# A change to a kernel

A Trainium2 kernel in raw Bass. Each change is traced through the code before it is run; then its result is given, and at the end why.

## The inputs

From the reference program:

~~~python
kernel_name = 'mk_flamingo_gated_d1_seqx_r8_79acd5'
~~~

The reference program's inputs, by name, type and shape:

~~~text
x: float32 [2, 512, 128]
ctx_1024: float32 [2, 154, 128]
g_xattn: float32 [1]
g_ffn: float32 [1]
L0_xattn_Wq: float32 [128, 128]
L0_xattn_Wk: float32 [128, 128]
L0_xattn_Wv: float32 [128, 128]
L0_xattn_Wo: float32 [128, 128]
L0_ffn_Wr: float32 [128, 8]
L0_ffn_W1: float32 [8, 128, 512]
L0_ffn_b1: float32 [8, 512]
L0_ffn_W2: float32 [8, 512, 128]
L0_ffn_b2: float32 [8, 128]
~~~

## The kernel

This version passes the check below. Parts that the changes do not touch are left out, as marked.

~~~python
from contextlib import ExitStack
import concourse.bass as bass
from concourse import mybir
F32 = mybir.dt.float32
F32R = mybir.dt.float32r
BF16 = mybir.dt.bfloat16
F16 = mybir.dt.float16
U32 = mybir.dt.uint32
ALU = mybir.AluOpType
ACT = mybir.ActivationFunctionType
AX = mybir.AxisListType
P = 128
B, S, D = 2, 512, 128
C = 154
H, HD = 16, 8
T = B * S
NT = T // P
QT = S // P
C1 = C - P
CP = P + 32
Q1 = S - P
E, F = 8, 512
FC = F // P
TOPK = 2
CAP = max(1, int(T * 1.25 / E))
SLOTS = TOPK * CAP
ST = -(-SLOTS // P)
LAST = SLOTS - (ST - 1) * P
ROW = 132
SCALE = float(HD) ** -0.5
NEG = -1e30
EPS = 1e-5
FAR = 8192.0
NG = 4 * B
VW = 32
SPLIT_FIRST = 4
ON_CHIP = 2
PRODUCTS = ((0, 0), (0, 1), (1, 0))
def groups_of_heads(qt):
    if qt == 0:
        return [(4 * n, 4, P) for n in range(4)]
    return [(0, 3, C), (3, 3, C), (6, 3, C), (9, 3, C), (12, 2, C), (14, 2, C)]
def build(nc, x, ctxT, gx, gf, wqT, wkT, wvT, woT, wr, w1, b1T, w2, b2T, out):
    with ExitStack() as stack:
        def sb(name, shape, dt=F32):
            return stack.enter_context(nc.sbuf_tensor(name, shape, dt))
        def psum(name, shape, dt=F32):
            return stack.enter_context(nc.psum_tensor(name, shape, dt))
        def sem(name):
            return stack.enter_context(nc.semaphore(name))
        slots = nc.dram_tensor("slots", (E * SLOTS, ROW), F32, kind="Internal").ap()
        results = nc.dram_tensor("results", (TOPK * T, D), F32, kind="Internal").ap()
        X = sb("X", [P, NT, D])
        CT = sb("CT", [P, B, P + 4 * 32])
        WQ, WK, WV, WO = (sb(n, [P, D]) for n in ("WQ", "WK", "WV", "WO"))
        WR = sb("WR", [P, E])
        W1 = sb("W1", [P, 2, F])
# ... lines 58 to 60 left out
        G = sb("G", [P, 2])
# ... lines 62 to 76 left out
        base = sb("base", [P, TOPK, E])
# ... lines 78 to 104 left out
        p0_all = sb("p0_all", [P, 2 * 4 * S])
# ... lines 106 to 117 left out
        x1 = X
# ... lines 119 to 121 left out
        WOT = wo_wr[:, 0:D]
        WRC = wo_wr[:, D:D + E]
        WOR = sb("WOR", [P, E])
# ... lines 125 to 130 left out
        onehot = sb("onehot", [P, NT, TOPK, E], BF16)
        diff = sb("diff", [P, NT])
        ediff = sb("ediff", [P, NT])
        weight = sb("weight", [P, NT, TOPK])
# ... lines 135 to 139 left out
        xs = parts_all[:, :].bitcast(F32).rearrange("p (e n r) -> p e n r", e=E, n=ST)
# ... lines 141 to 147 left out
        def sel(e, t):
            return sel_first[:, e, t, :] if t < QT else sel_last[:, e, t - QT, :]
# ... lines 150 to 153 left out
        w2_low = sb("w2_low", [P, SPLIT_FIRST, 2, FC, D], F32R)
        w2_high = q_pack_all[:, 0:(E - SPLIT_FIRST) * 2 * FC * D].rearrange(
            "p (e w c d) -> p e w c d", e=E - SPLIT_FIRST, w=2, c=FC)
        def gathered(e):
            return ((sc1, av)[e] if e < ON_CHIP else turn[e % 2])[:, 0:SLOTS]
        def w1_whole(e):
            return W1[:, e % 2] if e < SPLIT_FIRST else w_late[:, e - SPLIT_FIRST, 0]
        def w2_whole(e):
            return W2[:, e % 2] if e < SPLIT_FIRST else w_late[:, e - SPLIT_FIRST, 1].rearrange(
                "p (c d) -> p c d", c=FC)
        def w2_part(e):
            return w2_low[:, e] if e < SPLIT_FIRST else w2_high[:, e - SPLIT_FIRST]
        y = p1[:, :, :].rearrange("p t (n d) -> p t n d", d=D)
        gelu_first = sb("gelu_first", [P, 1])
        yT = sb("yT", [P, 2, ST * P])
        result_of = sb("result_of", [P, E, ST], U32)
        yk = xn_all[:, :].rearrange("p (n k d) -> p n k d", k=TOPK, n=NT)
        fin = X
        sc = psum("sc", [P, 4, 512])
        sc1 = psum("sc1", [P, 512])
        av = psum("av", [P, 512])
        turn = [psum(f"turn{n}", [P, 512]) for n in range(2)]
        x_in = [sem(f"x_in{b}") for b in range(B)]
        ctx_in, ctx_rep, wk_in, wv_in, wq_in, wo_in, small_in = (
            sem(n) for n in ("ctx_in", "ctx_rep", "wk_in", "wv_in", "wq_in", "wo_in", "small_in"))
        w_in = [sem(f"w_in{e}") for e in range(E)]
        pool_step = sem("pool_step")
        zero_ready = sem("zero_ready")
        consts1, consts2, consts3 = sem("consts1"), sem("consts2"), sem("consts3")
        laid = sem("laid")
        vec_step = sem("vec_step")
        var_ready, rstd_ready, xn_ready = sem("var_ready"), sem("rstd_ready"), sem("xn_ready")
        kv_ps, kT_ready, v_ready = (sem(n) for n in ("kv_ps", "kT_ready", "v_ready"))
        minus_ready, k_packed_ps, k_packed = sem("minus_ready"), sem("k_packed_ps"), sem("k_packed")
        q_packed_ps, q_packed = sem("q_packed_ps"), sem("q_packed")
        kT_split, kTr_first, kTr_ready, k_ready = sem("kT_split"), sem("kTr_first"), sem("kTr_ready"), sem("k_ready")
        xnT_ps, xnT_ready, q_ps, q_high, q_ready = (
# ... lines 191 to 198 left out
        cleared, zeroed = sem("cleared"), sem("zeroed")
        gate_ready = sem("gate_ready")
        rows_ready = sem("rows_ready")
        onehot_ready, slot_ready = sem("onehot_ready"), sem("slot_ready")
        centre_ready, router_ready = sem("centre_ready"), sem("router_ready")
        diff_ready, ediff_ready = sem("diff_ready"), sem("ediff_ready")
        sent = sem("sent")
        shift_ready = sem("shift_ready")
        sel_ready, rows_high, rows_split = sem("sel_ready"), sem("rows_high"), sem("rows_split")
        xs_in = [sem(f"xs_in{e}") for e in range(E)]
        xsT_high = sem("xsT_high")
        xsT_ps, xsT_ready = sem("xsT_ps"), sem("xsT_ready")
        h_ps, h_ready, h_split = sem("h_ps"), sem("h_ready"), sem("h_split")
        yT_ps, yT_ready, y_ps, y_ready = sem("yT_ps"), sem("yT_ready"), sem("y_ps"), sem("y_ready")
        back = [sem(f"back{n}") for n in range(2)]
        padded, result_rows = sem("padded"), sem("result_rows")
        yk_in = [sem(f"yk_in{n}") for n in range(4)]
        weights_ready, second_ready = sem("weights_ready"), sem("second_ready")
        fin_ready, stored = sem("fin_ready"), sem("stored")
        x_d = x.rearrange("(n p) d -> p n d", p=P)
        out_d = out.rearrange("(n p) d -> p n d", p=P)
        res_d = results.rearrange("(n p k) d -> p n (k d)", p=P, k=TOPK)
        blocks = ((0, QT), (QT, NT))
        NPIECES = 4
        BESIDE = [(6, 0, 1), (7, 0, 3)]
        BEHIND = [(5, 0, 0), (6, 0, 2)]
        ROUTER = {2: "weights", 4: "rows"}
        maxima_todo = [(b, qt, *h) for b in range(B) for i in range(4) for qt in range(QT)
                       for h in groups_of_heads(qt) if h[0] // 4 == i]
        shares = (7, 8, 6, 6, 6, 5, 5, 1)
        maxima_first = maxima_todo[:shares[0]]
        FIRST_HEADS = 6
        def maxima_beside(g, n):
            todo = maxima_todo[sum(shares[:g + 1]):sum(shares[:g + 2])]
            cut = (0, 1, 2, 3, 4, 5, None) if g else (0, 1, 2, 4, 5, 6, None)
            return todo[cut[n]:cut[n + 1]]
        turns = shares[0] * ["maximum"] + [("pack", 0)]
# ... lines 236 to 244 left out
        def fold_use(g):
            return sum(t[0] != "pack" for t in turns[:turns.index(("fold", g)) + 1])
        block = stack.enter_context(nc.Block())
        @block.sync
        def _(sp):
            sp.dma_start(X[:, 0:QT, :], x_d[:, 0:QT, :]).then_inc(x_in[0], 16)
            sp.dma_start(CT[:, :, 0:C], ctxT[:, :, 0:C]).then_inc(ctx_in, 16)
            sp.dma_start(CT[:, :, C:CP], ctxT[:, :, 0:CP - C]).then_inc(ctx_in, 16)
            sp.dma_start(X[:, QT:NT, :], x_d[:, QT:NT, :]).then_inc(x_in[1], 16)
            sp.dma_start(WV[:, :], wvT).then_inc(wv_in, 16)
            sp.wait_ge(zero_ready, 1)
            sp.dma_start(slots.rearrange("(p n) r -> p n r", p=P),
                         slot0[:, :].unsqueeze(1).to_broadcast([P, E * SLOTS // P, ROW])).then_inc(laid, 16)
            sp.dma_start(results.rearrange("(p n) d -> p n d", p=P),
                         zeros[:, :].unsqueeze(1).to_broadcast([P, TOPK * T // P, D])).then_inc(laid, 16)
            sp.dma_start(G[:, 0:1], gx.partition_broadcast(P)).then_inc(small_in, 16)
            sp.dma_start(G[:, 1:2], gf.partition_broadcast(P)).then_inc(small_in, 16)
            sp.dma_start(WR[:, :], wr).then_inc(small_in, 16)
            sp.dma_start(B1[:, :, :], b1T).then_inc(small_in, 16)
            sp.dma_start(WO[:, :], woT).then_inc(wo_in, 16)
            sp.dma_start(B2[:, :], b2T).then_inc(wo_in, 16)
            for e in range(E):
                if 2 <= e < SPLIT_FIRST:
                    sp.wait_ge(w_split, e - 1)
                if e == SPLIT_FIRST:
                    sp.wait_ge(pv_done, NG - 1)
                if e == SPLIT_FIRST + 2:
                    sp.wait_ge(pv_done, NG)
                sp.dma_start(w1_whole(e), w1[e]).then_inc(w_in[e], 16)
                sp.dma_start(w2_whole(e), w2[e].rearrange("(c p) d -> p c d", p=P)).then_inc(w_in[e], 16)
            sp.wait_ge(sent, 16 * NT * TOPK)
            sp.wait_ge(xsT_ps, ON_CHIP)
            for e in (ON_CHIP, *range(ON_CHIP), *range(ON_CHIP + 1, E)):
                r = slice(0, ROW) if e >= ON_CHIP else slice(D, ROW)
                full = slots[e * SLOTS:e * SLOTS + (ST - 1) * P, r].rearrange("(n p) r -> p n r", p=P)
                sp.dma_start(xs[:, e, 0:ST - 1, r], full).then_inc(xs_in[e], 16)
                sp.dma_start(xs[0:LAST, e, ST - 1, r],
                             slots[e * SLOTS + (ST - 1) * P:(e + 1) * SLOTS, r]).then_inc(xs_in[e], 16)
            for n in range(2):
                sp.wait_ge(back[n], 16 * E // 2 * ST)
            n = NT // NPIECES
            for c in range(NPIECES):
                sp.dma_start(yk[:, n * c:n * c + n].rearrange("p n k d -> p n (k d)"),
                             res_d[:, n * c:n * c + n, :]).then_inc(yk_in[c], 16)
            for c in range(NPIECES):
                sp.wait_ge(fin_ready, c + 1)
                sp.dma_start(out_d[:, n * c:n * c + n, :], fin[:, n * c:n * c + n, :]).then_inc(stored, 16)
            sp.wait_ge(stored, 16 * NPIECES)
        @block.gpsimd
        def _(pool):
            steps = [0]
            def step(ins):
                steps[0] += 1
                ins.then_inc(pool_step, 1)
                pool.wait_ge(pool_step, steps[0])
            pool.memset(zeros[:, :], 0.0)
            step(pool.memset(slot0[:, :], 0.0))
            step(pool.memset(slot0[:, D:D + 1], FAR))
# ... lines 303 to 309 left out
            pool.affine_select(out=head_mask[:, :, :], in_=head_mask[:, :, :], compare_op=ALU.is_ge,
                               fill=0.0, base=HD - 1, pattern=[[HD, 4], [32, 4]],
                               channel_multiplier=-1).then_inc(consts1, 1)
            step(pool.memset(minus_raw[:, :, :], 0.0))
            step(pool.affine_select(out=minus_raw[:, :, :], in_=minus_raw[:, :, :], compare_op=ALU.not_equal,
                                    fill=-1.0, base=-3 * HD, pattern=[[-32, 4], [-1, 2]],
                                    channel_multiplier=1))
            def packing(dst, part_of):
                for pair, part in enumerate(part_of):
                    m = dst[:, part, :, :, pair, :]
                    last = pool.affine_select(out=m, in_=m, compare_op=ALU.not_equal, fill=1.0, base=0,
                                              pattern=[[-HD, 4], [-32, 4], [-1, HD]], channel_multiplier=1)
                return last
            def root(tiles, n):
                pool.wait_ge(var_ready, n)
                nc.gpsimd.tensor_tensor(rstd[:, slice(*tiles)], mean_var[:, slice(*tiles), 1],
                                        half[:, slice(*tiles)], ALU.pow).then_inc(rstd_ready, 1)
# ... lines 327 to 340 left out
            def keys_for_max(b, h0):
                pool.tensor_tensor(kTr[:, b, h0:H],
                                   kT_part[:, 0, b, 0:C].unsqueeze(1).to_broadcast([P, H - h0, C]),
                                   head_mask[:, :, :].rearrange("p i j -> p (i j)")[:, h0:H].unsqueeze(2)
                                   .to_broadcast([P, H - h0, C]), ALU.mult).then_inc(kTr_ready, 1)
            pool.wait_ge(kT_split, 1)
            keys_for_max(0, FIRST_HEADS)
# ... lines 348 to 363 left out
            for b in range(B):
                pool.tensor_tensor(k1[:, b], k_pack[:, :, b, P:CP].unsqueeze(2).to_broadcast([P, 4, 4, 32]),
                                   block_mask[:, :].unsqueeze(1).unsqueeze(3).to_broadcast([P, 4, 4, 32]),
                                   ALU.mult).then_inc(k_ready, 1)
            pool.memset(upto[:, :], 1.0).then_inc(upto_cleared, 1)
            keys_for_max(1, 0)
# ... lines 370 to 382 left out
            pool.iota(rows[:, :, D], pattern=[[TOPK * P, NT]], base=0, channel_multiplier=TOPK,
                      allow_small_or_imprecise_dtypes=True).then_inc(consts3, 1)
            def split_weights(n):
                e = n // 2
                pool.wait_ge(w_in[e], 32)
                w, part = ((w1_whole(e), w1_part[:, e]), (w2_whole(e), w2_part(e)))[n % 2]
                step(pool.tensor_copy(part[:, 0], w))
                last = pool.tensor_tensor(part[:, 1], w, part[:, 0], ALU.subtract)
                if n % 2:
                    last.then_inc(w_split, 1)
            def later_keys(g):
                pool.wait_ge(sc_free, 3 * g + 2)
                m = p0[:, g % 2, :, 0:P]
                pool.affine_select(out=m, in_=m, compare_op=ALU.is_ge, fill=0.0, base=0,
                                   pattern=[[0, 4], [1, P]], channel_multiplier=-1).then_inc(masked, 1)
            for g in range(NG):
                if g == 7:
                    root(blocks[0], 3)
                later_keys(g)
                if g < SPLIT_FIRST:
                    split_weights(2 * g)
                    split_weights(2 * g + 1)
            pool.wait_ge(laid, 32)
            pool.wait_ge(consts3, 2)
            def send(k):
                t0, t1 = blocks[k]
                pool.wait_ge(slot_ready, k + 1)
                for c in range(TOPK * t0, TOPK * t1):
                    if c % TOPK == 0:
                        pool.wait_ge(rows_ready, 1 if k == 0 else 2 + c // TOPK - t0)
                    nc.gpsimd.indirect_dma_start(
                        out=slots, out_offset=bass.IndirectOffsetOnAxis(ap=slot_of[:, c:c + 1], axis=0),
                        in_=rows[:, c // TOPK, :], in_offset=None,
                        bounds_check=E * SLOTS - 1, oob_is_err=False).then_inc(sent, 16)
            send(0)
            root(blocks[1], 4)
            send(1)
            for e in range(E):
                pool.wait_ge(result_rows, 2 * e + 2)
                pool.wait_ge(y_ready, e + 1)
                for n in range(ST):
                    m = P if n < ST - 1 else LAST
                    nc.gpsimd.indirect_dma_start(
                        out=results, out_offset=bass.IndirectOffsetOnAxis(ap=result_of[0:m, e, n:n + 1], axis=0),
                        in_=y[0:m, e % 2, n, :], in_offset=None,
                        bounds_check=TOPK * T - 1, oob_is_err=False).then_inc(back[e % 2], 16)
        @block.scalar
        def _(act):
            act.dma_start(WK[:, :], wkT).then_inc(wk_in, 16)
            act.dma_start(WQ[:, :], wqT).then_inc(wq_in, 16)
            def clear(dst, n):
                return act.activation(dst, zeros[:, :].unsqueeze(1).to_broadcast([P, n, D]), ACT.Copy)
            act.wait_ge(zero_ready, 1)
            clear(v_all[:, :], 2 * B * H * VW // D).then_inc(zeroed, 1)
            clear(top[:, :, :, :].rearrange("p t h d -> p (t h d)"), QT * H * 4 * HD // D).then_inc(zeroed, 1)
            act.wait_ge(kv_ps, 1)
            act.activation(kT[:, :, :], sc1[:, 0:B * CP], ACT.Copy).then_inc(kT_ready, 1)
            def turned_rows(b):
                act.wait_ge(xnT_ps, b + 1)
                act.activation(xnT[:, b, :], sc[:, b, :], ACT.Copy).then_inc(xnT_ready, 1)
            def high_queries(b):
                act.wait_ge(q_ps, b + 1)
                act.activation(qT[:, 0, b, :], (sc[:, 2, :], sc1[:, :])[b], ACT.Copy).then_inc(q_high, 1)
            turned_rows(0)
            high_queries(0)
# ... lines 448 to 452 left out
            def place_values():
                act.wait_ge(kv_ps, 2)
                act.wait_ge(zeroed, 1)
                act.activation(v0[:, :, :, 0:HD],
                               av[:, 0:B * D].rearrange("p (b h d) -> p b h d", b=B, h=H),
                               ACT.Copy).then_inc(v_ready, 1)
                for j in range(4):
                    q = slice(32 * j, 32 * j + C1)
                    last_keys = av[q, B * D:2 * B * D].rearrange("p (b j i d) -> p b j i d", b=B, j=4, i=4)
                    act.activation(v1[q, :, :, j, 0:HD], last_keys[:, :, j], ACT.Copy).then_inc(v_ready, 1)
# ... lines 463 to 465 left out
            def pack(g):
                act.wait_ge(q_packed_ps, g + 1)
                act.activation(q_pack[:, g % 4, g // 4, :], turn[turns.index(("pack", g)) % 2][:, :],
                               ACT.Copy).then_inc(q_packed, 1)
# ... lines 470 to 473 left out
            def high_weights(e):
                act.wait_ge(w_in[e], 32)
                act.activation(w1_part[:, e, 0], w1_whole(e), ACT.Copy)
                act.activation(w2_part(e)[:, 0], w2_whole(e), ACT.Copy).then_inc(w_high, 1)
            def copy_values(g):
                act.wait_ge(pv_done, g + 1)
                if g >= 2:
                    act.wait_ge(turn_full, fold_use(g - 2))
                act.activation(oT[:, g % 2, :], av[:, :], ACT.Copy).then_inc(oT_ready, 1)
# ... lines 483 to 497 left out
            def normalised(k):
                act.wait_ge(shift_ready, 1)
                for t in range(*blocks[k]):
                    act.activation(rows[:, t, 0:D], x1[:, t, :], ACT.Identity, bias=shift[:, t:t + 1],
                                   scale=rstd[:, t:t + 1]).then_inc(rows_ready, 1)
            def high_of_rows(k):
                tiles = slice(*blocks[k])
                act.wait_ge(rows_ready, 1 + k * QT)
                act.activation(rows_part[:, 0, tiles, :], rows[:, tiles, 0:D], ACT.Copy).then_inc(rows_high, 1)
            def exp_of_difference(k):
                tiles = slice(*blocks[k])
                act.wait_ge(diff_ready, k + 1)
                act.activation(ediff[:, tiles], diff[:, tiles], ACT.Exp).then_inc(ediff_ready, 1)
# ... lines 511 to 518 left out
            def high_rows(e):
                act.wait_ge(xsT_ps, e + 1)
                if e >= 2:
                    act.wait_ge(h_ps, FC * (e - 1))
                act.activation(xsT[:, e % 2, 0, :], gathered(e), ACT.Copy).then_inc(xsT_high, 1)
            def add_bias(e):
                act.wait_ge(yT_ps, e + 1)
                if e >= 2:
                    act.wait_ge(y_ps, e - 1)
                act.activation(yT[:, e % 2, 0:SLOTS], (sc1, av)[e % 2][:, 0:SLOTS], ACT.Identity,
                               bias=B2[:, e:e + 1]).then_inc(yT_ready, 1)
            act.activation(gelu_first[:, :], G[:, 0:1], ACT.Gelu)
            act.wait_ge(wo_in, 32)
            def hidden(e):
                if e >= 2:
                    act.wait_ge(h_split, 2 * e - 2)
                for c in range(FC):
                    act.wait_ge(h_ps, FC * e + c + 1)
                    act.activation(hT[:, e % 2, c, :], sc[:, c, 0:SLOTS], ACT.Gelu,
                                   bias=B1[:, e, c:c + 1]).then_inc(h_ready, 1)
# ... lines 539 to 559 left out
        def _(pe):
            uses, full = [0], [0]
            occupied = [None, None]
            def bank(reader=None):
                n = uses[0] % 2
                uses[0] += 1
                if occupied[n]:
                    pe.wait_ge(*occupied[n])
                if reader is None:
                    full[0] += 1
                    reader = (turn_free, full[0])
                occupied[n] = reader
                return turn[n]
# ... lines 573 to 575 left out
            def queries(b):
                pe.wait_ge(xnT_ready, b + 1)
                if b:
                    pe.wait_ge(k_packed, 3)
                pe.matmul((sc[:, 2, :], sc1[:, :])[b], WQ[:, :], xnT[:, b, :], start=True,
                          stop=True).then_inc(q_ps, 1)
            def turn_rows(b):
                pe.wait_ge(xn_ready, b + 1)
                for t in range(QT):
                    mm = pe.transpose(sc[:, b, t * P:t * P + P], xn[:, QT * b + t, :], identf[:, :])
                mm.then_inc(xnT_ps, 1)
# ... lines 587 to 592 left out
            def pack_keys(i):
                if i >= 2:
                    pe.wait_ge(k_packed, i - 1)
                for part in range(2):
                    mm = pe.matmul((sc1, av)[i % 2][:, 0:B * CP],
                                   pack_k[:, part, i].rearrange("p j s d -> p (j s d)"),
                                   kT_part[:, part].rearrange("p b k -> p (b k)"), start=(part == 0),
                                   stop=(part == 1))
                mm.then_inc(k_packed_ps, 1)
# ... lines 602 to 618 left out
            def pack_dims(b, i, ps):
                for part in range(2):
                    pe.matmul(ps, pack_q[:, part, i].rearrange("p j s d -> p (j s d)"), qT[:, part, b, :],
                              start=(part == 0), stop=False, skip_group_check=True)
            def pack_maxima(i, ps):
                for t in range(QT):
                    mm = pe.matmul(ps[:, t * P:t * P + P],
                                   top[:, t, 4 * i:4 * i + 4, :].rearrange("p j s -> p (j s)"), identr[:, :],
                                   start=False, stop=True, skip_group_check=True)
                return mm
            def scores(g):
                b, i = divmod(g, 4)
                pe.wait_ge(q_packed, g + 1)
                if g:
                    pe.wait_ge(sc_free, 3 * g - 1)
                for j in range(4):
                    q = slice(32 * j, 32 * j + 32)
                    mm = pe.matmul(sc[:, j, :], k_pack[q, i, b, 0:P], q_pack[q, i, b, :], start=True, stop=True,
                                   skip_group_check=True)
                    if j % 2:
                        mm.then_inc(sc_full, 1)
            def last_scores(g):
                b, i = divmod(g, 4)
                if g:
                    pe.wait_ge(sc_free, 3 * g)
                pe.matmul(sc1[:, 0:Q1], k1[:, b, i].rearrange("p j k -> p (j k)"), q_pack[:, i, b, P:S],
                          start=True, stop=False, skip_group_check=True)
                pe.matmul(sc1[:, 0:32], identb[:, :], mask_k1[:, :], start=False, stop=True,
                          skip_group_check=True).then_inc(sc_full, 1)
            def values(g):
                b, i = divmod(g, 4)
                if g:
                    pe.wait_ge(oT_ready, g)
                pe.wait_ge(sc_free, 3 * g + 3)
                pe.wait_ge(masked, g + 1)
                for j in range(4):
                    pe.matmul(av[32 * j:32 * j + VW, :], v0[:, b, 4 * j + i, :], p0[:, g % 2, j, :],
                              start=True, stop=False, skip_group_check=True)
            def last_values(g):
                b, i = divmod(g, 4)
                pe.matmul(av[:, P:S], v1[:, b, i].rearrange("p j d -> p (j d)"), p1[:, g % 2, :],
                          start=False, stop=True, skip_group_check=True).then_inc(pv_done, 1)
            def fold_parts(g):
                pe.wait_ge(oT_ready, g + 1)
                ps = bank()
                for t in range(QT):
                    mm = pe.transpose(ps[:, t * P:t * P + P], oT[:, g % 2, t * P:t * P + P], identf[:, :])
                mm.then_inc(turn_full, 1)
                use_of["fold", g] = full[0]
            def fill(ps, n):
                for _ in range(n):
                    pe.matmul(ps, identb[:, :], mask_q[:, :, :].rearrange("p h k -> p (h k)"), start=True, stop=True,
                              skip_group_check=True)
# ... lines 672 to 734 left out
            def pack(g):
                b, i = divmod(g, 4)
                ps = bank((q_packed, g + 1))
                pack_dims(b, i, ps[:, :])
                pe.wait_ge(turn_free, use_of["maxima", g])
                pack_maxima(i, ps).then_inc(q_packed_ps, 1)
            def project_values():
                pe.wait_ge(wv_in, 16)
                pe.wait_ge(ctx_rep, B)
                pe.wait_ge(k_packed, 4)
                for b in range(B):
                    pe.matmul(av[:, b * D:b * D + D], CT[:, b, 0:P], WV[:, :], start=(b == 0), stop=True,
                              skip_group_check=True)
                for b in range(B):
                    mm = pe.matmul(av[:, (B + b) * D:(B + b) * D + D], CT[:, b, P:P + 128], WV[:, :],
                                   start=False, stop=True, skip_group_check=True)
                mm.then_inc(kv_ps, 1)
# ... lines 752 to 809 left out
            def gather_on_chip(e, k):
                ps = gathered(e)
                pe.wait_ge(rows_split, k + 1)
                pe.wait_ge(sel_ready, 1 if k == 0 else e + 2)
                if k == 0:
                    pe.wait_ge(sc_free, 3 * NG)
# ... lines 816 to 831 left out
            def gather(e):
                ps = turn[e % 2]
                pe.wait_ge(xs_in[e], 32)
                if e < ON_CHIP + 2:
                    pe.wait_ge(turn_free, full[0])
                else:
                    pe.wait_ge(xsT_ready, e - 1)
                for n in range(ST):
                    m = P if n < ST - 1 else LAST
                    mm = pe.transpose(ps[:, n * P:n * P + m], xs[0:m, e, n, 0:D], identf[0:m, 0:m])
                mm.then_inc(xsT_ps, 1)
            def up(e):
                if e < SPLIT_FIRST:
                    pe.wait_ge(w_split, e + 1)
                else:
                    pe.wait_ge(w_late_split, e - SPLIT_FIRST + 1)
                pe.wait_ge(xsT_ready, e + 1)
                if e == 0:
                    pe.wait_ge(sc_free, 3 * NG)
                for c in range(FC):
                    if e:
                        pe.wait_ge(h_ready, FC * (e - 1) + c + 1)
                    for wp, xp in PRODUCTS:
                        mm = pe.matmul(sc[:, c, 0:SLOTS], w1_part[:, e, wp, c * P:c * P + P],
                                       xsT[:, e % 2, xp, :], start=(wp == xp == 0), stop=(wp == 1))
                    mm.then_inc(h_ps, 1)
            def down(e, chunks=range(FC)):
                ps = (sc1, av)[e % 2][:, 0:SLOTS]
                if e >= 2:
                    pe.wait_ge(y_ready, e - 1)
                for c in chunks:
                    if c % 2 == 0:
                        pe.wait_ge(h_split, 2 * e + c // 2 + 1)
                    for wp, hp in PRODUCTS:
                        mm = pe.matmul(ps, w2_part(e)[:, wp, c, :], hT_part[:, e % 2, hp, c, :],
                                       start=(c == 0 and wp == hp == 0), stop=(c == FC - 1 and wp == 1))
                if chunks[-1] == FC - 1:
                    mm.then_inc(yT_ps, 1)
            def turn_results(e):
                pe.wait_ge(yT_ready, e + 1)
                pe.wait_ge(padded, 1)
                for n in range(ST):
                    mm = pe.transpose((sc1, av)[e % 2][:, n * P:n * P + P], yT[:, e % 2, n * P:n * P + P],
                                      identf[:, :])
                mm.then_inc(y_ps, 1)
# ... lines 877 to 879 left out
            down(0, range(FC // 2))
            up(1)
            down(0, range(FC // 2, FC))
            turn_results(0)
            down(1)
            gather(ON_CHIP)
            turn_results(1)
            for e in range(ON_CHIP, E):
                if e + 1 < E:
                    gather(e + 1)
                up(e)
                if e >= ON_CHIP + 2:
                    turn_results(e - 2)
                if e > ON_CHIP:
                    down(e - 1)
            turn_results(E - 2)
            down(E - 1)
            turn_results(E - 1)
        @block.vector
        def _(dve):
            steps, uses, banks, norms = [0], [0], [0], [0]
            def step(ins):
                steps[0] += 1
                ins.then_inc(vec_step, 1)
                dve.wait_ge(vec_step, steps[0])
            def bank():
                uses[0] += 1
                dve.wait_ge(turn_full, uses[0])
                banks[0] += 1
                return turn[(banks[0] - 1) % 2]
            def pass_bank():
                banks[0] += 1
            def statistics(tiles, src):
                for t in range(*tiles):
                    last = dve.bn_stats(stats[:, t, :], src[:, t, :])
                step(last)
                for t in range(*tiles):
                    last = dve.bn_aggr(mean_var[:, t, :], stats[:, t, :])
                step(last)
                v = mean_var[:, slice(*tiles), 1]
                dve.tensor_scalar(v, v, EPS, None, ALU.add).then_inc(var_ready, 1)
            def layernorm(tiles, src, dst, ready):
                norms[0] += 1
                dve.wait_ge(rstd_ready, norms[0])
                for t in range(*tiles):
                    last = dve.tensor_scalar(dst[:, t, 0:D], src[:, t, :], mean_var[:, t, 0:1],
                                             rstd[:, t:t + 1], ALU.subtract, ALU.mult)
                last.then_inc(ready, 1)
            def maxima(todo):
                for b, qt, h0, nh, keys in todo:
                    ps = bank()
                    dve.tensor_reduce(top[:, qt, h0:h0 + nh, 3 * HD],
                                      ps[:, 0:nh * keys].rearrange("p (h k) -> p h k", h=nh),
                                      AX.X, ALU.max).then_inc(turn_free, 1)
            def normalise(g):
                ps = bank()[:, :].rearrange("p (t j d) -> p t j d", t=QT, j=4)
                step(dve.reciprocal(inv[:, g], ps[:, :, :, HD]))
                dve.tensor_tensor(attn[:, :, g % 4], ps[:, :, :, 0:HD],
                                  inv[:, g].unsqueeze(3).to_broadcast([P, QT, 4, HD]),
                                  ALU.mult).then_inc(turn_free, 1)
            def copy_turned(dst, k):
                t0, t1 = blocks[k]
                ps = bank()
                dve.tensor_copy(dst[:, t0 % QT * P:t0 % QT * P + (t1 - t0) * P],
                                ps[:, 0:(t1 - t0) * P]).then_inc(turn_free, 1)
            def router(part):
                ps = bank()
                if part == "weights":
                    dve.tensor_copy(wo_wr[:, :], ps[:, 0:D + E]).then_inc(turn_free, 1)
                    dve.wait_ge(turn_free, uses[0])
                if part == "rows":
                    dve.tensor_copy(WOR[:, :], ps[:, 0:E])
                    dve.tensor_tensor(given[:, :, :], ps[:, E:E + NT * E].rearrange("p (t e) -> p t e", e=E),
                                      std[:, :].unsqueeze(2).to_broadcast([P, NT, E]),
                                      ALU.mult).then_inc(turn_free, 1)
                    dve.wait_ge(turn_free, uses[0])
                dve.sem_inc(router_ready, 1)
            def add_attention(k):
                tiles = slice(*blocks[k])
                ps = bank()
                dve.scalar_tensor_tensor(x1[:, tiles, :].rearrange("p t d -> p (t d)"),
                                         ps[:, 0:(tiles.stop - tiles.start) * D], gate[:, 0:1],
                                         X[:, tiles, :].rearrange("p t d -> p (t d)"),
                                         ALU.mult, ALU.add).then_inc(turn_free, 1)
            def residual(k):
                add_attention(k)
                dve.wait_ge(turn_free, uses[0])
                statistics(blocks[k], x1)
            def row_logits(k):
                t0, t1 = blocks[k]
                ps = bank()
                dve.wait_ge(gate_ready, 1)
                dve.scalar_tensor_tensor(logits[:, t0:t1, :], ps[:, 0:(t1 - t0) * E].rearrange("p (t e) -> p t e", e=E),
                                         gate[:, 0:1], given[:, t0:t1, :], ALU.mult, ALU.add).then_inc(turn_free, 1)
                dve.wait_ge(turn_free, uses[0])
            def largest(k):
                for t in range(*blocks[k]):
                    last = dve.max(best[:, t, :], logits[:, t, :])
                return last
            def largest_at(k):
                for t in range(*blocks[k]):
                    last = dve.max_index(best_at[:, t, :], best[:, t, :], logits[:, t, :])
                return last
            def chosen_experts(k):
                t0, t1 = blocks[k]
                return dve.tensor_copy(chosen[:, t0:t1, :], best_at[:, t0:t1, 0:TOPK])
            def mark(k):
                t0, t1 = blocks[k]
                n = t1 - t0
                dve.wait_ge(consts3, 2)
                dve.tensor_tensor(onehot[:, t0:t1].rearrange("p t k e -> p (t k) e"),
                                  expert_no[:, :].unsqueeze(1).to_broadcast([P, n * TOPK, E]),
                                  chosen[:, t0:t1, :].rearrange("p t k -> p (t k)").unsqueeze(2)
                                  .to_broadcast([P, n * TOPK, E]), ALU.is_equal).then_inc(onehot_ready, 1)
                dve.tensor_tensor(diff[:, t0:t1], best[:, t0:t1, 1], best[:, t0:t1, 0], ALU.subtract)
            def places_of_experts(k):
                t0, t1 = blocks[k]
                n = t1 - t0
                cols = slice(TOPK * t0, TOPK * t1)
                dve.wait_ge(onehot_ready, k + 1)
                step(dve.tensor_tensor(picked[:, cols, :].rearrange("p (t k) e -> p t (k e)", k=TOPK),
                                       onehot[:, t0:t1].rearrange("p t k e -> p t (k e)"),
                                       base[:, :, :].rearrange("p k e -> p (k e)").unsqueeze(1)
                                       .to_broadcast([P, n, TOPK * E]), ALU.mult))
                step(dve.tensor_reduce(first[:, cols], picked[:, cols, :], AX.X, ALU.add))
            def choose(k):
                row_logits(k)
                step(largest(k))
                step(largest_at(k))
                step(chosen_experts(k))
                mark(k)
                places_of_experts(k)
# ... lines 1012 to 1028 left out
            def select_rows(k, experts):
                dve.wait_ge(slot_ready, k + 1)
                t0, t1 = blocks[k]
                part = (sel_first, sel_last)[k][:, experts]
                for t in range(t0, t1):
                    for c in range(TOPK):
                        last = dve.tensor_scalar(part[:, :, t - t0, c * CAP:c * CAP + CAP], place_no[:, experts],
                                                 float(c * CAP), slot_f[:, TOPK * t + c:TOPK * t + c + 1],
                                                 ALU.add, ALU.is_equal)
                last.then_inc(sel_ready, 1)
            def low_of_rows(k):
                tiles = slice(*blocks[k])
                dve.wait_ge(rows_high, k + 1)
                dve.tensor_tensor(rows_part[:, 1, tiles, :], rows[:, tiles, 0:D], rows_part[:, 0, tiles, :],
                                  ALU.subtract).then_inc(rows_split, 1)
            def scale_difference(k):
                tiles = slice(*blocks[k])
                dve.tensor_tensor(diff[:, tiles], diff[:, tiles], rstd[:, tiles], ALU.mult).then_inc(diff_ready, 1)
            def place(k):
# ... lines 1048 to 1059 left out
                dve.tensor_tensor(slot_of[:, cols], first[:, cols], over[:, cols],
                                  ALU.add).then_inc(slot_ready, 1)
            dve.memset(pack_k_raw, 0.0)
            dve.memset(pack_q_raw, 0.0).then_inc(cleared, 1)
# ... lines 1064 to 1068 left out
            dve.wait_ge(consts2, 1)
            dve.tensor_reduce(minus_one[:, :], minus_raw[:, :, :], AX.XY, ALU.add).then_inc(minus_ready, 1)
            dve.wait_ge(kT_ready, 1)
            step(dve.tensor_copy(kT_part[:, 0], kT[:, :, :]))
            dve.tensor_tensor(kT_part[:, 1], kT[:, :, :], kT_part[:, 0], ALU.subtract).then_inc(kT_split, 1)
            dve.tensor_tensor(kTr[:, 0, 0:FIRST_HEADS],
                              kT_part[:, 0, 0, 0:C].unsqueeze(1).to_broadcast([P, FIRST_HEADS, C]),
                              head_mask[:, :, :].rearrange("p i j -> p (i j)")[:, 0:FIRST_HEADS].unsqueeze(2)
                              .to_broadcast([P, FIRST_HEADS, C]), ALU.mult).then_inc(kTr_first, 1)
            layernorm((QT, NT), X, xn, xn_ready)
            def low_queries(b):
                dve.wait_ge(q_high, b + 1)
                dve.tensor_tensor(qT[:, 1, b, :], (sc[:, 2, :], sc1[:, :])[b], qT[:, 0, b, :],
                                  ALU.subtract).then_inc(q_ready, 1)
# ... lines 1083 to 1087 left out
            def after(k, n):
                if n == 0:
                    copy_turned(attnT, k)
                if n == 1:
                    choose(k)
                if n == 2:
                    residual(k)
                if n == 3:
                    place(k)
            for g in range(NG + 2):
# ... lines 1098 to 1118 left out
                if g == 1:
                    dve.wait_ge(rstd_ready, 2)
                    dve.tensor_tensor(std[:, :], mean_var[:, :, 1], rstd[:, :], ALU.mult)
                    dve.tensor_scalar(centre[:, :], identf[:, :], -1.0 / D, None, ALU.add).then_inc(centre_ready, 1)
                    dve.wait_ge(centre_ready, 1)
                if g in ROUTER:
# ... lines 1125 to 1130 left out
            dve.scalar_tensor_tensor(shift[:, last_tiles], mean_var[:, last_tiles, 0], -1.0, rstd[:, last_tiles],
                                     ALU.mult, ALU.mult).then_inc(shift_ready, 1)
            select_rows(1, slice(0, 1))
            scale_difference(1)
            low_of_rows(1)
            def mix():
                dve.wait_ge(ediff_ready, len(blocks))
                step(dve.tensor_scalar(weight[:, :, 1], ediff[:, :], 1.0, None, ALU.add))
                step(dve.reciprocal(diff[:, :], weight[:, :, 1]))
                step(dve.tensor_scalar(weight[:, :, 0], diff[:, :], gate[:, 1:2], None, ALU.mult))
                dve.tensor_tensor(weight[:, :, 1], weight[:, :, 0], ediff[:, :], ALU.mult).then_inc(weights_ready, 1)
            def low_rows(e):
                dve.wait_ge(xsT_high, e + 1)
                dve.tensor_tensor(xsT[:, e % 2, 1, :], gathered(e), xsT[:, e % 2, 0, :],
                                  ALU.subtract).then_inc(xsT_ready, 1)
            def results_out(e):
                dve.wait_ge(y_ps, e + 1)
                if e >= 2:
                    dve.wait_ge(back[e % 2], 16 * ST * (e // 2))
                dve.tensor_copy(y[:, e % 2, :, :], (sc1, av)[e % 2][:, 0:ST * D]
                                .rearrange("p (n d) -> p n d", d=D)).then_inc(y_ready, 1)
            def split_hidden(e, chunks=range(0, FC, 2)):
                t = e % 2
                if e >= 2:
                    dve.wait_ge(yT_ps, e - 1)
                for c in chunks:
                    dve.wait_ge(h_ready, FC * e + c + 2)
                    h = hT[:, t, c:c + 2, :]
                    step(dve.tensor_copy(hT_part[:, t, 0, c:c + 2, 0:SLOTS], h))
                    dve.tensor_tensor(hT_part[:, t, 1, c:c + 2, 0:SLOTS], h, hT_part[:, t, 0, c:c + 2, 0:SLOTS],
                                      ALU.subtract).then_inc(h_split, 1)
            dve.memset(yT[:, :, SLOTS:ST * P], 0.0).then_inc(padded, 1)
            def low_weights(e):
                dve.wait_ge(w_high, e - SPLIT_FIRST + 1)
                dve.tensor_tensor(w1_part[:, e, 1], w1_whole(e), w1_part[:, e, 0], ALU.subtract)
                dve.tensor_tensor(w2_part(e)[:, 1], w2_whole(e), w2_part(e)[:, 0],
                                  ALU.subtract).then_inc(w_late_split, 1)
            def rows_of_results(e):
                dve.wait_ge(xs_in[e], 32)
                dve.tensor_tensor(result_of[:, e, 0:ST - 1], xs[:, e, 0:ST - 1, D], choice_row[:, 0:ST - 1],
                                  ALU.add).then_inc(result_rows, 1)
                dve.tensor_tensor(result_of[0:LAST, e, ST - 1:ST], xs[0:LAST, e, ST - 1, D:D + 1],
                                  choice_row[0:LAST, ST - 1:ST], ALU.add).then_inc(result_rows, 1)
            low_rows(0)
            select_rows(1, slice(1, 2))
            split_hidden(0, (0,))
            low_rows(1)
            split_hidden(0, (2,))
            split_hidden(1)
            mix()
            results_out(0)
            low_weights(SPLIT_FIRST)
            low_rows(ON_CHIP)
            results_out(1)
            low_weights(SPLIT_FIRST + 1)
            for e in range(ON_CHIP, E):
                if e + 1 < E:
                    low_rows(e + 1)
                if e >= ON_CHIP + 2:
                    results_out(e - 2)
                split_hidden(e)
                for n in range(e + 1) if e == ON_CHIP else (e,):
                    rows_of_results(n)
                if e < SPLIT_FIRST:
                    low_weights(e + SPLIT_FIRST - ON_CHIP + 2)
            results_out(E - 2)
            results_out(E - 1)
            n = NT // NPIECES
            for c in range(NPIECES):
                tiles = slice(n * c, n * c + n)
                dve.wait_ge(yk_in[c], 16)
                for t in range(n * c, n * c + n):
                    last = dve.scalar_tensor_tensor(fin[:, t, :], yk[:, t, 0, :], weight[:, t, 0:1],
                                                    x1[:, t, :], ALU.mult, ALU.add)
                step(last)
                dve.wait_ge(second_ready, c + 1)
                dve.tensor_tensor(fin[:, tiles, :], fin[:, tiles, :], yk[:, tiles, 1, :],
                                  ALU.add).then_inc(fin_ready, 1)
def kernel(x, ctx_1024, g_xattn, g_ffn, L0_xattn_Wq, L0_xattn_Wk, L0_xattn_Wv, L0_xattn_Wo,
           L0_ffn_Wr, L0_ffn_W1, L0_ffn_b1, L0_ffn_W2, L0_ffn_b2):
    import numpy as np
    from concourse import bacc
    from concourse.bass_utils import run_bass_kernel_spmd
    woT = np.transpose(np.reshape(L0_xattn_Wo, (D, 4, 4, HD)), (2, 1, 3, 0)).reshape(D, D)
    arrays = {
        "x": np.reshape(x, (T, D)),
# ... lines 1217 to 1231 left out
    for name, a in arrays.items():
        arrays[name] = a = np.ascontiguousarray(a)
        args.append(nc.dram_tensor(name, a.shape, mybir.dt.from_np(a.dtype), kind="ExternalInput").ap())
    out = nc.dram_tensor("out", (T, D), F32, kind="ExternalOutput").ap()
# ... lines 1236 to 1239 left out
~~~

## The check

Each version is built for the chip and then run in the instruction-level simulator with its race detector on. The run must end, and the outputs must be finite and agree with the reference within bounds. A version can fail by a data race, a semaphore race, a deadlock, NaN or inf, wrong values, a read of memory that it has not written, or a refusal by the build. The simulator fills memory that was never written with NaN and refuses most reads of bytes that still belong to an earlier tile.

## Change 1, to the kernel above

~~~diff
--- before.py
+++ after.py
@@ -169,6 +169,11 @@
         result_of = sb("result_of", [P, E, ST], U32)
         yk = xn_all[:, :].rearrange("p (n k d) -> p n k d", k=TOPK, n=NT)
         fin = X
+        tok_no = W1[:, :, :].rearrange("p e f -> p (e f)")
+        hot = p0_all[:, 0:ST * T].rearrange("p (n t) -> p n t", n=ST)
+        tok_of = sb("tok_of", [P, ST])
+        last_pick = sb("last_pick", [P, NT, TOPK])
+        last_weight = sb("last_weight", [P, NT])
         sc = psum("sc", [P, 4, 512])
         sc1 = psum("sc1", [P, 512])
         av = psum("av", [P, 512])
@@ -214,6 +219,7 @@
         padded, result_rows = sem("padded"), sem("result_rows")
         yk_in = [sem(f"yk_in{n}") for n in range(4)]
         weights_ready, second_ready = sem("weights_ready"), sem("second_ready")
+        tok_ready, hot_ready, last_ps = sem("tok_ready"), sem("hot_ready"), sem("last_ps")
         fin_ready, stored = sem("fin_ready"), sem("stored")
         x_d = x.rearrange("(n p) d -> p n d", p=P)
         out_d = out.rearrange("(n p) d -> p n d", p=P)
@@ -281,7 +287,7 @@
                 sp.dma_start(xs[0:LAST, e, ST - 1, r],
                              slots[e * SLOTS + (ST - 1) * P:(e + 1) * SLOTS, r]).then_inc(xs_in[e], 16)
             for n in range(2):
-                sp.wait_ge(back[n], 16 * E // 2 * ST)
+                sp.wait_ge(back[n], 16 * ST * len(range(n, E - 1, 2)))
             n = NT // NPIECES
             for c in range(NPIECES):
                 sp.dma_start(yk[:, n * c:n * c + n].rearrange("p n k d -> p n (k d)"),
@@ -402,6 +408,9 @@
                 if g < SPLIT_FIRST:
                     split_weights(2 * g)
                     split_weights(2 * g + 1)
+                if g == SPLIT_FIRST:
+                    pool.iota(tok_no, pattern=[[1, T]], base=0, channel_multiplier=0,
+                              allow_small_or_imprecise_dtypes=True).then_inc(tok_ready, 1)
             pool.wait_ge(laid, 32)
             pool.wait_ge(consts3, 2)
             def send(k):
@@ -417,7 +426,7 @@
             send(0)
             root(blocks[1], 4)
             send(1)
-            for e in range(E):
+            for e in range(E - 1):
                 pool.wait_ge(result_rows, 2 * e + 2)
                 pool.wait_ge(y_ready, e + 1)
                 for n in range(ST):
@@ -895,6 +904,17 @@
             turn_results(E - 2)
             down(E - 1)
             turn_results(E - 1)
+            pe.wait_ge(hot_ready, ST)
+            pe.wait_ge(y_ready, E)
+            pe.wait_ge(h_ready, FC * E)
+            for t in range(NT):
+                for n in range(ST):
+                    m = P if n < ST - 1 else LAST
+                    mm = pe.matmul(sc[:, t // 2, t % 2 * P:t % 2 * P + P], hot[0:m, n, t * P:t * P + P],
+                                   y[0:m, (E - 1) % 2, n, :], start=(t % 2 == n == 0), stop=(n == ST - 1),
+                                   skip_group_check=True)
+                if t % 2:
+                    mm.then_inc(last_ps, 1)
         @block.vector
         def _(dve):
             steps, uses, banks, norms = [0], [0], [0], [0]
@@ -1171,6 +1191,27 @@
                                   ALU.add).then_inc(result_rows, 1)
                 dve.tensor_tensor(result_of[0:LAST, e, ST - 1:ST], xs[0:LAST, e, ST - 1, D:D + 1],
                                   choice_row[0:LAST, ST - 1:ST], ALU.add).then_inc(result_rows, 1)
+            def tokens_of_last(n):
+                m = P if n < ST - 1 else LAST
+                if n == 0:
+                    dve.wait_ge(tok_ready, 1)
+                    dve.wait_ge(xs_in[E - 1], 32)
+                    dve.tensor_scalar(tok_of[:, 0:ST - 1], xs[:, E - 1, 0:ST - 1, D], 1.0 / TOPK, None, ALU.mult)
+                    step(dve.tensor_scalar(tok_of[0:LAST, ST - 1:ST], xs[0:LAST, E - 1, ST - 1, D:D + 1], 1.0 / TOPK,
+                                           None, ALU.mult))
+                dve.tensor_scalar(hot[0:m, n, :], tok_no[0:m], tok_of[0:m, n:n + 1], None,
+                                  ALU.is_equal).then_inc(hot_ready, 1)
+            def mix_of_last():
+                dve.wait_ge(weights_ready, 1)
+                step(dve.tensor_tensor(last_pick[:, :, :], onehot[:, :, :, E - 1], weight[:, :, :], ALU.mult))
+                dve.tensor_reduce(last_weight[:, :], last_pick[:, :, :], AX.X, ALU.add)
+            def add_last(c):
+                n = NT // NPIECES
+                dve.wait_ge(last_ps, c + 1)
+                for t in range(n * c, n * c + n):
+                    last = dve.scalar_tensor_tensor(x1[:, t, :], sc[:, t // 2, t % 2 * P:t % 2 * P + P],
+                                                    last_weight[:, t:t + 1], x1[:, t, :], ALU.mult, ALU.add)
+                return last
             low_rows(0)
             select_rows(1, slice(1, 2))
             split_hidden(0, (0,))
@@ -1178,6 +1219,7 @@
             split_hidden(0, (2,))
             split_hidden(1)
             mix()
+            mix_of_last()
             results_out(0)
             low_weights(SPLIT_FIRST)
             low_rows(ON_CHIP)
@@ -1189,12 +1231,18 @@
                 if e >= ON_CHIP + 2:
                     results_out(e - 2)
                 split_hidden(e)
-                for n in range(e + 1) if e == ON_CHIP else (e,):
-                    rows_of_results(n)
+                if e < E - 1:
+                    for n in range(e + 1) if e == ON_CHIP else (e,):
+                        rows_of_results(n)
+                if SPLIT_FIRST <= e < SPLIT_FIRST + ST:
+                    tokens_of_last(e - SPLIT_FIRST)
                 if e < SPLIT_FIRST:
                     low_weights(e + SPLIT_FIRST - ON_CHIP + 2)
             results_out(E - 2)
             results_out(E - 1)
+            for c in range(NPIECES):
+                last = add_last(c)
+            step(last)
             n = NT // NPIECES
             for c in range(NPIECES):
                 tiles = slice(n * c, n * c + n)
~~~

### Trace

1. Hunks in order.
 - New names: `tok_no` is a view of all of `W1` (2*512 = 1024 columns). `hot` is `p0_all[:, 0:3072]` as [P,3,1024]. New small tiles are `tok_of`, `last_pick`, `last_weight`.
 - New semaphores: `tok_ready`, `hot_ready`, `last_ps`.
 - SP: the `back[n]` totals change to 16*3*4 = 192 and 16*3*3 = 144.
 - Pool: an iota into `tok_no` at g == 4, and the result loop shrinks to `range(E - 1)`.
 - PE: 8*3 matmuls of `hot` and `y[:, 1]` into `sc`.
 - DVE: `tokens_of_last`, `mix_of_last`, `add_last` are added, and `rows_of_results(7)` is removed.
 - Constants: CAP 160, SLOTS 320, ST 3, LAST 64, NT 8, FC 4.

2. Removed scatter and its counts. `rows_of_results` now runs for 0,1,2 at e=2, then 3, 4, 5, 6, giving 2*7 = 14 increments of `result_rows`. Pool's last trip, e=6, waits 14, so it is met. `back[0]` receives experts 0,2,4,6, which is 4*3*16 = 192. `back[1]` receives 1,3,5, which is 144. SP waits exactly these full totals. `results_out(7)` waits `16 * ST * (7 // 2)` = 144, which is also reachable. Could partial completions of later DMAs meet an intermediate wait? `results_out(3)` waits 48 on `back[1]`, and expert 3's DMAs need `y_ready` 4, which comes after it. That closes it.

3. `tok_no` over `W1`. Who still uses W1 at the iota? `w1_whole(e)` points there only for e<4. Pool splits experts 0..3 at g=0..3, and each split first waits `w_in[e]` ≥ 32, so both DMAs into each half have landed. Pool's last read of W1 is the `tensor_tensor` for n=6. After it come two more Pool operations with a `step` wait for n=7, then `later_keys(4)`, then the iota. The Trainium skill says cores are not a barrier to one another, but the `step` wait for n=7 sits on a Pool operation after n=6's `tensor_tensor` and covers it too, so this write after read is ordered. DMAs for e≥4 go to `w_late`. The iota gives 0..1023, exact in fp32. DVE waits `tok_ready` 1. Closed.

4. `hot` over `p0_all`. The definition of `w_late` is left out. The SP waits on `pv_done` before loading e=4 and e=6, and the size 4*2*512 = 4096, suggest that it lies on this buffer. If so, `hot[0..2]` cover experts 4, 5, 6. Last readers: `high_weights(e)` on ScalarE, followed by `w_high`, and `low_weights(e)` on DVE, which waits `w_high`. DVE calls low_weights 4 and 5 before the loop, 6 at e=2 and 7 at e=3. `tokens_of_last(0)` comes at e=4, after all of them on the same engine, and its own `step` wait, on a younger VectorE instruction, comes before the write of `hot`. PE reads only `w1_part` and `w2_part`. The DMAs were waited on through `w_in`. The attention reads of p0 precede the DMA through `pv_done`. This closes on the printed users.

5. `tok_of` values. `rows[:, :, D]` holds 2*(128t+p), and halving gives the token number. An unused slot holds 8192, giving 4096, which matches no column. `xs_in[7]` is waited to 32 at e=4. SP issues that load after `sent` and `xsT_ps` ≥ 2, neither of which needs this point of DVE, so no cycle forms. The second `tensor_scalar` is inside `step`, and DVE runs in order, so both tok_of parts are finished before the compare. For n=2 only partitions 0:64 are written and read. Operands are a `[P,1]` fp32 scalar and SBUF tensors, legal for VectorE.

6. PE matmuls. The output row is the token and the contraction runs over slots: `hot[0:m, n, t*P:...]` by `y[0:m, 1, n, :]`. K is 128, 128, 64 and N is 128. Flags: for t=0, n=0 `start` is true and clears bank 0's bits; n=1,2 accumulate. For t=1, n=0 has no start: columns 128:256 have clear bits, so they are overwritten, and n=1,2 accumulate. The same holds for t=6,7 in bank 3. No second start hits a bank. Do padded slots inject NaN? Their rows come from `slot0`, finite, and `hot` is zero there. The dtype of `p1` behind `y` is in a left-out line; an fp32 pairing with `hot` cannot be confirmed or denied.

7. Bank ownership. `sc` was last read by the Gelu of expert 7; PE waits `h_ready` 32. `y_ready` 8 covers `results_out(7)`, and `hot_ready` 3 covers the three compares. DVE reads bank c after `last_ps` ≥ c+1, given at t=2c+1, when PE is finished with bank c and moves to bank c+1. DVE touches no other sc bank. `scalar_tensor_tensor` has one PSUM input and one SBUF tensor. No collision.

8. `mix_of_last`. It waits `weights_ready` 1, so `weight[:, :, 1]` is visible. `onehot[:, :, :, 7]` is 1 for the choice equal to 7. The product is in `step`, then reduced over two choices. `last_weight` is read much later, after many `vec_step` waits of younger DVE instructions. A dropped token has no matching slot, so its weight multiplies zero. Top-2 experts differ, so at most one choice counts. Rows in `results` for expert 7 keep the laid zeros, hence `yk` adds nothing for them.

9. `add_last` updates x1 = X. ScalarE's reads of x1 in `normalised` precede `rows_ready`, then the sends, then `xs_in`, which DVE has waited on. The `step(last)` follows all eight updates before `fin` reads x1. Each `fin` tile is stored only after `fin_ready`. Ordered.

10. Earlier `yk` load. The old `back[1]` total implied expert 7 was finished. Now SP may load `yk` into `xn_all` while `down(7)` and `turn_results(7)` run. Is anything of expert 7 in `xn_all`? `y_ready` 7 follows `turn_results(6)`, which on PE follows `up(7)` and `down(6)`; the remaining reads include `w2_part(7)` in `q_pack_all`, `hT_part`, `yT`, `B2`, `identf`, and `y` and `hot` in the new matmuls. No printed line puts these in `xn_all`; where `hT_part` lives is left out. The `results` DRAM reads have full `back` counts. ScalarE's second product is left out, and its inputs `yk_in` and `weights_ready` are unchanged.

11. Progress at the end: DVE `results_out(7)` → `y_ready` 8 → PE matmuls → `last_ps` → `add_last` → final mix. `results_out(7)` needs `back[1]` 144, from Pool experts 1, 3, 5, needing earlier `y_ready` and `result_rows`. No circle.

12. Weighing: counts, accumulation flags, token mapping and reuse all close on printed lines. The riskiest new access is `hot` over the late weights, closed by `low_weights(7)` at e=3 and the `step` wait before `tokens_of_last(0)` writes `hot` at e=4. Residual doubt lies in the earlier `yk` load and the hidden layout. The forecast is a pass.

Verdict before the run: it passes the check (chance of passing: 80 in 100).

### Result

The version passed the check. It also gave the right result on a Trainium2 chip.

## Why change 1 passed

A near version failed with a data race:

~~~text
PsumBankConflict: PSUM bank conflict (core 0): DVE READ(sc) and the earlier PE WRITE(sc) both use PSUM bank 0, partitions 0-31, and nothing orders them: the earlier instruction is PE instruction #590 and engine DVE is only synchronized with PE instructions through #585.
Prior Instruction I-1580 :  PE Matmult out=[dt.float32@sc_set+384:[[2048, 128], [1, 128]]] in=[dt.float32@p1_set+512:[[768, 128], [1, 128]], dt.float32@p0_all_set+1408:[[4096, 128], [1, 128]]] start_tensor_calc=False stop_tensor_calc=False tile_size=(128, 128) tile_position=(0, 0) 
[cut]
~~~

From that version to this one:

~~~diff
--- before.py
+++ after.py
@@ -911,6 +911,6 @@
                 for n in range(ST):
                     m = P if n < ST - 1 else LAST
-                    mm = pe.matmul(sc[:, t // QT, t % QT * P:t % QT * P + P], hot[0:m, n, t * P:t * P + P],
-                                   y[0:m, (E - 1) % 2, n, :], start=(t % QT == n == 0), stop=(n == ST - 1),
+                    mm = pe.matmul(sc[:, t // 2, t % 2 * P:t % 2 * P + P], hot[0:m, n, t * P:t * P + P],
+                                   y[0:m, (E - 1) % 2, n, :], start=(t % 2 == n == 0), stop=(n == ST - 1),
                                    skip_group_check=True)
                 if t % 2:
@@ -1210,5 +1210,5 @@
                 dve.wait_ge(last_ps, c + 1)
                 for t in range(n * c, n * c + n):
-                    last = dve.scalar_tensor_tensor(x1[:, t, :], sc[:, t // QT, t % QT * P:t % QT * P + P],
+                    last = dve.scalar_tensor_tensor(x1[:, t, :], sc[:, t // 2, t % 2 * P:t % 2 * P + P],
                                                     last_weight[:, t:t + 1], x1[:, t, :], ALU.mult, ALU.add)
                 return last
~~~

The riskiest place is the hand-over of `sc` from PE to DVE. PE gives `last_ps` at every odd t, and `add_last(c)` waits for `c + 1` before it reads tiles 2c and 2c+1. With `t // 2`, those two tiles fill bank c. PE then goes on to bank c+1, so DVE never reads a bank that PE is still writing.

The near version used `t // QT` with QT = 4, so tiles 0 to 3 shared bank 0 while `last_ps` still rose after tile 1. The message shows this. The write at `sc_set+384` with `p0_all_set+1408` (1024 + 384) is t = 3, n = 1. PE #590 is five matmuls after #585, which places #585 at t = 1, n = 2, the one that carries the first `last_ps`. DVE was ordered through #585 only.

The columns are disjoint, but the PSUM page says that two engines on one bank and quadrant collide whatever the columns. That rule decides the case, and the message applies it too.

The start flag follows the new layout. `start=(t % 2 == n == 0)` fires once per bank, at even t. The odd tile finds clear bits in its own columns, overwrites, then accumulates.

The trace in hindsight. The forecast was right, and step 7 decided it: `last_ps` comes when PE leaves bank c. Step 6 closed the start flags. 

Step 12 ranked `hot` over the late weights as riskiest, whereas the near version failed at the bank hand-over that step 7 covers. Step 4 rested on a guess about where `w_late` lies; the message confirms only that `hot` is in `p0_all`. Step 6 left the dtype of `p1` open, and the message prints float32 for both operands. Step 10 left open what `hT_part` overlays; its lines are not printed, but the simulator's race detector found no conflict with the earlier `yk` load, and the chip result was right.

To carry over. When PE hands PSUM results to another engine piece by piece, map each semaphore increment to the banks: every tile still to be written after the increment must lie in a bank (or at least a quadrant) that the reader does not touch, unless PE first waits for the reader, and no start flag may fire in a bank and quadrant where another group is still accumulating.
